# DLRM tower: start-up semaphores for the row-index and identity constants, in a raw five-engine kernel with a split last step

A Trainium2 kernel in raw Bass, reviewed for correctness before it was run.

## The reference

~~~python
import numpy as np
import jax
import jax.numpy as jnp
def _softmax(x, axis=-1):
    return jax.nn.softmax(x, axis=axis)
def _gelu(x):
    return jax.nn.gelu(x, approximate=True)
def _silu(x):
    return jax.nn.silu(x)
def _sigmoid(x):
    return jax.nn.sigmoid(x)
def _layernorm(x, axis=-1, eps=1e-05):
    m = jnp.mean(x, axis=axis, keepdims=True)
    v = jnp.var(x, axis=axis, keepdims=True)
    return (x - m) / jnp.sqrt(v + eps)
def _scatter_add(tgt, idx, src, axis=0):
    return tgt.at[idx].add(src)
def _segment_sum(src, seg, n):
    return jax.ops.segment_sum(src, seg, n)
kernel_name = 'mk_dlrm_tower_d1_rec_r8_702ea5'
def setup_inputs(seed: int=0):
    np.random.seed(seed)
    _w = jnp.asarray
    def _rec_inputs():
        import jax
        import jax.numpy as jnp
        _tk = jax.random.key(seed)
        ids = jnp.stack([jax.random.randint(jax.random.fold_in(_tk, 200 + f), (2048,), 0, v, jnp.int32) for f, v in enumerate([1250, 12500, 1250, 125000, 1250, 1250, 1000, 1000, 12500, 1000, 1000, 1000, 1000, 1250, 12500, 1000, 1000, 12500, 12500, 1000, 12500, 1250, 1000, 1250, 1250, 12500])], axis=1)
        tbl_0 = 0.05 * jax.random.normal(jax.random.fold_in(_tk, 500 + 0), (1250, 128), jnp.float32)
        tbl_1 = 0.05 * jax.random.normal(jax.random.fold_in(_tk, 500 + 1), (12500, 128), jnp.float32)
        tbl_2 = 0.05 * jax.random.normal(jax.random.fold_in(_tk, 500 + 2), (1250, 128), jnp.float32)
        tbl_3 = 0.05 * jax.random.normal(jax.random.fold_in(_tk, 500 + 3), (125000, 128), jnp.float32)
        tbl_4 = 0.05 * jax.random.normal(jax.random.fold_in(_tk, 500 + 4), (1250, 128), jnp.float32)
        tbl_5 = 0.05 * jax.random.normal(jax.random.fold_in(_tk, 500 + 5), (1250, 128), jnp.float32)
        tbl_6 = 0.05 * jax.random.normal(jax.random.fold_in(_tk, 500 + 6), (1000, 128), jnp.float32)
        tbl_7 = 0.05 * jax.random.normal(jax.random.fold_in(_tk, 500 + 7), (1000, 128), jnp.float32)
        tbl_8 = 0.05 * jax.random.normal(jax.random.fold_in(_tk, 500 + 8), (12500, 128), jnp.float32)
        tbl_9 = 0.05 * jax.random.normal(jax.random.fold_in(_tk, 500 + 9), (1000, 128), jnp.float32)
        tbl_10 = 0.05 * jax.random.normal(jax.random.fold_in(_tk, 500 + 10), (1000, 128), jnp.float32)
        tbl_11 = 0.05 * jax.random.normal(jax.random.fold_in(_tk, 500 + 11), (1000, 128), jnp.float32)
        tbl_12 = 0.05 * jax.random.normal(jax.random.fold_in(_tk, 500 + 12), (1000, 128), jnp.float32)
        tbl_13 = 0.05 * jax.random.normal(jax.random.fold_in(_tk, 500 + 13), (1250, 128), jnp.float32)
        tbl_14 = 0.05 * jax.random.normal(jax.random.fold_in(_tk, 500 + 14), (12500, 128), jnp.float32)
        tbl_15 = 0.05 * jax.random.normal(jax.random.fold_in(_tk, 500 + 15), (1000, 128), jnp.float32)
        tbl_16 = 0.05 * jax.random.normal(jax.random.fold_in(_tk, 500 + 16), (1000, 128), jnp.float32)
        tbl_17 = 0.05 * jax.random.normal(jax.random.fold_in(_tk, 500 + 17), (12500, 128), jnp.float32)
        tbl_18 = 0.05 * jax.random.normal(jax.random.fold_in(_tk, 500 + 18), (12500, 128), jnp.float32)
        tbl_19 = 0.05 * jax.random.normal(jax.random.fold_in(_tk, 500 + 19), (1000, 128), jnp.float32)
        tbl_20 = 0.05 * jax.random.normal(jax.random.fold_in(_tk, 500 + 20), (12500, 128), jnp.float32)
        tbl_21 = 0.05 * jax.random.normal(jax.random.fold_in(_tk, 500 + 21), (1250, 128), jnp.float32)
        tbl_22 = 0.05 * jax.random.normal(jax.random.fold_in(_tk, 500 + 22), (1000, 128), jnp.float32)
        tbl_23 = 0.05 * jax.random.normal(jax.random.fold_in(_tk, 500 + 23), (1250, 128), jnp.float32)
        tbl_24 = 0.05 * jax.random.normal(jax.random.fold_in(_tk, 500 + 24), (1250, 128), jnp.float32)
        tbl_25 = 0.05 * jax.random.normal(jax.random.fold_in(_tk, 500 + 25), (12500, 128), jnp.float32)
        _rk = jax.random.fold_in(_tk, 7)
        r_dense_x = -0.000514642 + 1.00011 * jax.random.normal(jax.random.fold_in(_rk, 101), (2048, 128), jnp.float32)
        W_top1 = 0.0456912 * jax.random.normal(jax.random.fold_in(_tk, 801), (479, 512), jnp.float32)
        W_top2 = 0.0441942 * jax.random.normal(jax.random.fold_in(_tk, 802), (512, 256), jnp.float32)
        W_top3 = 0.0625 * jax.random.normal(jax.random.fold_in(_tk, 803), (256, 1), jnp.float32)
        b_top1 = jnp.zeros((512,), jnp.float32)
        b_top2 = jnp.zeros((256,), jnp.float32)
        return (r_dense_x, ids, tbl_0, tbl_1, tbl_2, tbl_3, tbl_4, tbl_5, tbl_6, tbl_7, tbl_8, tbl_9, tbl_10, tbl_11, tbl_12, tbl_13, tbl_14, tbl_15, tbl_16, tbl_17, tbl_18, tbl_19, tbl_20, tbl_21, tbl_22, tbl_23, tbl_24, tbl_25, W_top1, b_top1, W_top2, b_top2, W_top3)
    r_dense_x, ids, tbl_0, tbl_1, tbl_2, tbl_3, tbl_4, tbl_5, tbl_6, tbl_7, tbl_8, tbl_9, tbl_10, tbl_11, tbl_12, tbl_13, tbl_14, tbl_15, tbl_16, tbl_17, tbl_18, tbl_19, tbl_20, tbl_21, tbl_22, tbl_23, tbl_24, tbl_25, W_top1, b_top1, W_top2, b_top2, W_top3 = _rec_inputs()
    def _L0_rec_setup():
        import jax, jax.numpy as jnp
        import numpy as np
        F = 26
        D = 128
        B = 2048
        _TRIU_I, _TRIU_J = np.triu_indices(F + 1, k=1)
        _TRIU_I = jnp.asarray(_TRIU_I)
        _TRIU_J = jnp.asarray(_TRIU_J)
        key = jax.random.key(seed)
        k1, k2 = jax.random.split(key)
        sparse_x = jax.random.normal(k1, (B, F, D), dtype=jnp.float32)
        dense_x = jax.random.normal(k2, (B, D), dtype=jnp.float32)
        return {'sparse_x': sparse_x, 'dense_x': dense_x}
    _L0_rec_all = _L0_rec_setup()
    _L0_rec_in = {k: v for k, v in _L0_rec_all.items() if k in ()}
    del _L0_rec_all
    return {'r_dense_x': r_dense_x, 'ids': ids, 'tbl_0': tbl_0, 'tbl_1': tbl_1, 'tbl_2': tbl_2, 'tbl_3': tbl_3, 'tbl_4': tbl_4, 'tbl_5': tbl_5, 'tbl_6': tbl_6, 'tbl_7': tbl_7, 'tbl_8': tbl_8, 'tbl_9': tbl_9, 'tbl_10': tbl_10, 'tbl_11': tbl_11, 'tbl_12': tbl_12, 'tbl_13': tbl_13, 'tbl_14': tbl_14, 'tbl_15': tbl_15, 'tbl_16': tbl_16, 'tbl_17': tbl_17, 'tbl_18': tbl_18, 'tbl_19': tbl_19, 'tbl_20': tbl_20, 'tbl_21': tbl_21, 'tbl_22': tbl_22, 'tbl_23': tbl_23, 'tbl_24': tbl_24, 'tbl_25': tbl_25, 'W_top1': W_top1, 'b_top1': b_top1, 'W_top2': W_top2, 'b_top2': b_top2, 'W_top3': W_top3}
def reference(r_dense_x, ids, tbl_0, tbl_1, tbl_2, tbl_3, tbl_4, tbl_5, tbl_6, tbl_7, tbl_8, tbl_9, tbl_10, tbl_11, tbl_12, tbl_13, tbl_14, tbl_15, tbl_16, tbl_17, tbl_18, tbl_19, tbl_20, tbl_21, tbl_22, tbl_23, tbl_24, tbl_25, W_top1, b_top1, W_top2, b_top2, W_top3):
    import jax
    import jax.numpy as jnp
    def _L0_rec_ref(sparse_x, dense_x):
        import jax, jax.numpy as jnp
        import numpy as np
        F = 26
        D = 128
        B = 2048
        _TRIU_I, _TRIU_J = np.triu_indices(F + 1, k=1)
        _TRIU_I = jnp.asarray(_TRIU_I)
        _TRIU_J = jnp.asarray(_TRIU_J)
        combined = jnp.concatenate([sparse_x, dense_x[:, None, :]], axis=1)
        interact = jnp.einsum('bfd,bgd->bfg', combined, combined)
        return interact[:, _TRIU_I, _TRIU_J]
    e = jnp.stack([tbl_0[ids[:, 0]], tbl_1[ids[:, 1]], tbl_2[ids[:, 2]], tbl_3[ids[:, 3]], tbl_4[ids[:, 4]], tbl_5[ids[:, 5]], tbl_6[ids[:, 6]], tbl_7[ids[:, 7]], tbl_8[ids[:, 8]], tbl_9[ids[:, 9]], tbl_10[ids[:, 10]], tbl_11[ids[:, 11]], tbl_12[ids[:, 12]], tbl_13[ids[:, 13]], tbl_14[ids[:, 14]], tbl_15[ids[:, 15]], tbl_16[ids[:, 16]], tbl_17[ids[:, 17]], tbl_18[ids[:, 18]], tbl_19[ids[:, 19]], tbl_20[ids[:, 20]], tbl_21[ids[:, 21]], tbl_22[ids[:, 22]], tbl_23[ids[:, 23]], tbl_24[ids[:, 24]], tbl_25[ids[:, 25]]], axis=1)
    z = _L0_rec_ref(e, r_dense_x)
    z = z.reshape(z.shape[0], -1)
    h = jnp.concatenate([z, r_dense_x], axis=1)
    h = jnp.maximum(h @ W_top1 + b_top1, 0.0)
    h = jnp.maximum(h @ W_top2 + b_top2, 0.0)
    y = h @ W_top3
    return y
_drawn_inputs = setup_inputs
def setup_inputs(seed=0):
    import zlib
    import numpy as np
    out = dict(_drawn_inputs(seed))
    spreads = {'b_top1': (0.0, 0.1), 'b_top2': (0.0, 0.1)}
    factors = {}
    for name, (base, spread) in spreads.items():
        noise = np.random.default_rng([zlib.crc32(name.encode()), seed]).standard_normal(out[name].shape)
        drawn = base * np.exp(spread * noise) if base else spread * noise
        out[name] = jnp.asarray(drawn.astype(out[name].dtype))
    for name, factor in factors.items():
        out[name] = (out[name] * factor).astype(out[name].dtype)
    return out
~~~

## The kernel before

This version failed with a semaphore race:

~~~text
SemaphoreRace: DVE (I-1818) waits for semaphore $100 consts_made >= 3, which can be met by DVE (I-1814) (incremented it to 3) and also by Pool (I-55) (incremented it to 4): on hardware the wait may pass after either.
~~~

~~~python
from contextlib import ExitStack
import concourse.bass as bass
from concourse import mybir
F32 = mybir.dt.float32
F32R = mybir.dt.float32r
I32 = mybir.dt.int32
I16 = mybir.dt.int16
ALU = mybir.AluOpType
ACT = mybir.ActivationFunctionType
B, D, F = 2048, 128, 26
NF = F + 1
H1, H2 = 512, 256
P = 128
TILE = P
STEP = 2 * TILE
TILES, STEPS = B // TILE, B // STEP
N1, N2 = H1 // P, H2 // P
OH_FIELDS = (6, 7, 9, 10, 11, 12, 15, 16, 19, 22)
OH_ROWS = 1000
NOH = len(OH_FIELDS)
KT = -(-OH_ROWS // P)
KB = 1
UNIT = 2
UNITS = NOH // UNIT
FILLS = KT // KB
BUFS = 12
GATHERED = tuple(f for f in range(F) if f not in OH_FIELDS)
NG = len(GATHERED)
NV = NG + 1
SLOT_OF = (F,) + GATHERED + OH_FIELDS
QF = 4
QUADS = [range(a, a + QF) for a in range(1, NV, QF)]
NQ = len(QUADS)
assert NOH % UNIT == 0 and KT % KB == 0 and NG % QF == 0
S4, SM, HALF_P = 4, 2, 64
GROUPS = TILE // S4
BANKG = 8
GBANKS = GROUPS // BANKG
GCOLS = SM * NF
DQ, DB = 4, 3
LAST_D = DQ * DB + 1
LAST_N = NF // DB
KZ = DQ * NF + LAST_N
ROW_J = NF + LAST_D
Z_DMAS = DQ + DB
WRAP = NF - LAST_D
TURN_DMAS = 2 * S4
assert NF * (NF - 1) // 2 == NF * LAST_D and LAST_N * DB == NF and KZ <= P
def chunk_rows(k):
    return min(P, OH_ROWS - P * k)
def tower_kernel(nc, x, ids_g, ids_oh, gathered, oh_tables, w1_pairs, w1_dense, w2, w3, b1, b2, out):
    ctx = ExitStack()
    with ctx:
        sb = lambda name, shape, dt=F32: ctx.enter_context(nc.sbuf_tensor(name, shape, dt))
        ps = lambda name, shape: ctx.enter_context(nc.psum_tensor(name, shape, F32))
        sem = lambda name: ctx.enter_context(nc.semaphore(name))
        ident = sb("ident", [P, P])
        row_i = sb("row_i", [P, KT], I32)
        row_of = sb("row_of", [P, KT])
        tab = sb("tab", [P, NOH, 2, KT, D], F32R)
        w1_sb = sb("w1_sb", [P, DB + 1, H1])
        w2_sb = sb("w2_sb", [P, N1, H2])
        w3_sb = sb("w3_sb", [P, N2])
        b1_sb = sb("b1_sb", [P, N1])
        b2_sb = sb("b2_sb", [P, N2])
        idx = sb("idx", [P, TILES, NG], I32)
        xs = [sb(f"xs{e}", [P, STEP]) for e in range(2)]
        rows = [sb(f"rows{u}", [P, NG, D]) for u in range(2)]
        ids_b = sb("ids_b", [P, NOH, STEP], I16)
        onehot = [sb(f"onehot{r}", [P, KB, UNIT, STEP], F32R) for r in range(BUFS)]
        emb = [sb(f"emb{e}", [P, STEP, NF]) for e in range(2)]
        gram = sb("gram", [P, SM, NF, GROUPS])
        z = [sb(f"z{e}", [P, 2, S4, DB, GROUPS]) for e in range(2)]
        h1 = sb("h1", [P, N1, STEP])
        h2 = sb("h2", [P, N2, STEP])
        y_sb = sb("y_sb", [HALF_P + 1, TILE])
        turn = [nc.dram_tensor(f"turn{u}", (S4 * NF, ROW_J * GROUPS), F32) for u in range(2)]
        ps_t = [ps(f"ps_t{i}", [P, QF, TILE]) for i in range(2)]
        ps_g = [ps(f"ps_g{i}", [P, 512]) for i in range(2)]
        ps_o = [ps(f"ps_o{i}", [P, UNIT, STEP]) for i in range(2)]
        ps_l = [ps(f"ps_l{i}", [P, 2, STEP]) for i in range(2)]
        consts_made = sem("consts_made")
        small_in = sem("small_in")
        idx_in = [sem(f"idx_in{i}") for i in range(2)]
        ids_in = [sem(f"ids_in{o}") for o in range(UNITS)]
        x_in = [sem(f"x_in{u}") for u in range(2)]
        x_kept = sem("x_kept")
        rows_in = [[sem(f"rows_in{u}_{k}") for k in range(NQ)] for u in range(2)]
        chunk_in = [sem(f"chunk_in{r}") for r in range(13)]
        chunk_h = sem("chunk_h")
        chunk_l = sem("chunk_l")
        gram_zeroed = sem("gram_zeroed")
        onehot_made = sem("onehot_made")
        onehot_used = sem("onehot_used")
        unit_kept = sem("unit_kept")
        quad_turned = sem("quad_turned")
        quad_kept = sem("quad_kept")
        gram_done = sem("gram_done")
        gram_kept = [sem(f"gram_kept{h}") for h in range(2)]
        turn_out = [sem(f"turn_out{u}") for u in range(2)]
        z_in = [sem(f"z_in{u}") for u in range(2)]
        weights_in = sem("weights_in")
        w1_done = sem("w1_done")
        w1_tail = sem("w1_tail")
        h1_made = sem("h1_made")
        w2_done = sem("w2_done")
        h2_made = sem("h2_made")
        w3_done = sem("w3_done")
        y_made = sem("y_made")
        y_out = sem("y_out")
        block = ctx.enter_context(nc.Block())
        f32 = lambda ap: ap.bitcast(F32)
        stage = emb[1][:].rearrange("p a b -> p (a b)")
        NSTAGE = 13
        chunks = []
        for n in range(NOH):
            for ks in (range(0, KT // 2), range(KT // 2, KT)):
                chunks.append((n, ks))
        NCHUNKS = len(chunks)
        LOADS = [sum(1 for k in ks if chunk_rows(k) < P) + 1 for n, ks in chunks]
        def stage_of(c):
            return stage[:, 512 * (c % NSTAGE):512 * (c % NSTAGE + 1)]
        def chunk_count(c):
            return 16 * sum(LOADS[b] for b in range(c + 1) if b % NSTAGE == c % NSTAGE)
        def chunk_parts(c):
            n, ks = chunks[c]
            at = stage_of(c)
            full = [k for k in ks if chunk_rows(k) == P]
            at = at.rearrange("p (k d) -> p k d", d=D)
            a, b = full[0], full[-1] + 1
            pieces = [(oh_tables[n][P * a:P * b, :].rearrange("(k p) d -> p k d", p=P), at[:, 0:b - a, :],
                       tab[:, n, 0, a:b, :], tab[:, n, 1, a:b, :])]
            for k in ks:
                r = chunk_rows(k)
                if r < P:
                    pieces.append((oh_tables[n][P * k:P * k + r, :], at[0:r, k - a, :],
                                   tab[0:r, n, 0, k, :], tab[0:r, n, 1, k, :]))
            return pieces
        def unit_at(t, o):
            return t * UNITS + o
        def fill_at(t, o, h):
            return (t * UNITS + o) * FILLS + h
        def quad_at(tile, k):
            return tile * NQ + k
        def by_vector(e, a, b, c0, c1):
            return emb[e][:, c0:c1, a:b]
        def x_of(t):
            return emb[t % 2][:].rearrange("p (u g s) f -> p u s g f", u=2, s=S4)[:, :, :, :, 0]
        def strip_at(s):
            return HALF_P * (s // SM) + NF * (s % SM), s % SM
        def strip_out(u, s):
            p, c = strip_at(s)
            to = turn[u].ap().rearrange("(s i) n -> s i n", s=S4)
            own = gram[p:p + NF, c].rearrange("p j g -> p (j g)")
            wrap = gram[p + WRAP:p + NF, c].rearrange("p j g -> p (j g)")
            return [(own, to[s, :, 0:NF * GROUPS]), (wrap[:, 0:LAST_D * GROUPS], to[s, WRAP:, NF * GROUPS:])]
        def z_back(tile):
            row = ROW_J * GROUPS
            u, e = tile % 2, tile // 2 % 2
            to = z[e][:, u].rearrange("p s d g -> p s (d g)")
            return [(bass.AP(turn[u], (DB * q + 1) * GROUPS, [[row + GROUPS, NF], [NF * row, S4], [1, DB * GROUPS]]),
                     to[NF * q:NF * (q + 1), :, :]) for q in range(DQ)] + [
                    (bass.AP(turn[u], LAST_D * GROUPS + LAST_N * blk * (row + GROUPS),
                             [[row + GROUPS, LAST_N], [NF * row, S4], [1, GROUPS]]),
                     z[e][DQ * NF:KZ, u, :, blk, :]) for blk in range(DB)]
        def tail_chunk(u, n):
            if u == 0:
                return ps_o[0][:].rearrange("p a b -> p (a b)")[:, TILE * n:TILE * (n + 1)]
            return (ps_o[1], ps_t[0])[n // 2][:, n % 2, 0:TILE]
        def gram_of(h):
            return gram[0:P].rearrange("p s j g -> p (s j) g")[:, :, BANKG * h:BANKG * (h + 1)]
        def products_of(h):
            return ps_g[h % 2][0:P, 0:BANKG * GCOLS].rearrange("p (g c) -> p c g", c=GCOLS)
        @block.gpsimd
        def _(pool):
            nc.gpsimd.memset(ident[:], 0.0).then_inc(consts_made, 1)
            nc.gpsimd.iota(row_i[:], pattern=[[P, KT]], base=0, channel_multiplier=1).then_inc(consts_made, 1)
            pool.wait_ge(consts_made, 2)
            nc.gpsimd.affine_select(out=ident[:], in_=ident[:], compare_op=ALU.not_equal, fill=1.0, base=0,
                                    pattern=[[-1, P]], channel_multiplier=1).then_inc(consts_made, 1)
            def gather(tile):
                u = tile % 2
                if tile < 2:
                    pool.wait_ge(idx_in[tile], 16)
                for k, slots in enumerate(QUADS):
                    if tile >= 2:
                        pool.wait_ge(quad_turned, quad_at(tile - 2, k) + 1)
                    for v in slots:
                        nc.gpsimd.indirect_dma_start(
                            out=rows[u][:, v - 1, :], out_offset=None, in_=gathered[GATHERED.index(SLOT_OF[v])],
                            in_offset=bass.IndirectOffsetOnAxis(ap=idx[:, tile, v - 1:v], axis=0),
                        ).then_inc(rows_in[u][k], 16)
            for tile in range(TILES):
                gather(tile)
        @block.sync
        def _(sp):
            def load_x(t):
                if t >= 2:
                    sp.wait_ge(w1_done, 2 * (t - 1))
                sp.dma_start(xs[t % 2][:], x[t]).then_inc(x_in[t % 2], 16)
            def load_ids(t, o):
                if t:
                    sp.wait_ge(onehot_made, fill_at(t - 1, o, FILLS - 1) + 1)
                fs = slice(UNIT * o, UNIT * (o + 1))
                sp.dma_start(ids_b[:, fs, :], ids_oh[t, fs, :].partition_broadcast(P)).then_inc(ids_in[o], 16)
            def load_chunk(c):
                if c >= NSTAGE:
                    sp.wait_ge(chunk_l, c - NSTAGE + 1)
                for src, at, _, _ in chunk_parts(c):
                    sp.dma_start(at, src).then_inc(chunk_in[c % NSTAGE], 16)
            def load_weights():
                sp.dma_start(w1_sb[0:KZ, 0:DB, :], w1_pairs).then_inc(weights_in, 16)
                sp.dma_start(w1_sb[:, DB, :], w1_dense).then_inc(weights_in, 16)
                sp.dma_start(w2_sb[:], w2).then_inc(weights_in, 16)
            def spread(tile):
                u = tile % 2
                for h in range(2):
                    sp.wait_ge(gram_kept[h], GBANKS // 2 * (tile + 1))
                if tile >= 2:
                    sp.wait_ge(z_in[u], Z_DMAS * 16 * (tile // 2))
                for s in range(S4 // 2 if tile == TILES - 1 else S4):
                    for src, to in strip_out(u, s):
                        sp.dma_start(to, src).then_inc(turn_out[u], 16)
            def fetch_z(tile):
                u = tile % 2
                t = tile // 2
                if t >= 2:
                    sp.wait_ge(w1_done, 2 * (t - 1))
                sp.wait_ge(turn_out[u], TURN_DMAS * 16 * (tile // 2 + 1))
                for src, to in z_back(tile)[:DQ] if tile == TILES - 1 else z_back(tile):
                    sp.dma_start(to, src).then_inc(z_in[u], 16)
            def store_y(t):
                sp.wait_ge(y_made, t + 1)
                for u in range(2):
                    sp.dma_start(out.rearrange("b o -> o b")[:, STEP * t + TILE * u:STEP * t + TILE * (u + 1)],
                                 y_sb[HALF_P * u:HALF_P * u + 1, :]).then_inc(y_out, 16)
            def store_tail(u):
                sp.wait_ge(y_made, STEPS + u)
                a = STEP * (STEPS - 1) + TILE * u
                sp.dma_start(out.rearrange("b o -> o b")[:, a:a + TILE], y_sb[HALF_P * u:HALF_P * u + 1, :]).then_inc(y_out, 16)
            sp.dma_start(idx[:, 0, :], ids_g[:, 0, :]).then_inc(idx_in[0], 16)
            for c in range(4):
                load_chunk(c)
            sp.dma_start(idx[:, 1:, :], ids_g[:, 1:, :]).then_inc(idx_in[1], 16)
            load_x(0)
            for c in range(4, NCHUNKS):
                load_chunk(c)
            load_x(1)
            load_weights()
            for o in range(UNITS):
                load_ids(1, o)
            spread(0)
            fetch_z(0)
            for o in range(UNITS):
                load_ids(2, o)
            for t in range(1, STEPS):
                spread(2 * t - 1)
                fetch_z(2 * t - 1)
                if t + 2 < STEPS:
                    load_ids(t + 2, 0)
                    load_ids(t + 2, 1)
                    load_ids(t + 2, 2)
                spread(2 * t)
                fetch_z(2 * t)
                if t + 1 < STEPS:
                    load_x(t + 1)
                if t + 2 < STEPS:
                    load_ids(t + 2, 3)
                    load_ids(t + 2, 4)
                if t + 1 < STEPS:
                    store_y(t - 1)
            spread(TILES - 1)
            fetch_z(TILES - 1)
            store_y(STEPS - 2)
            store_tail(0)
            store_tail(1)
            sp.wait_ge(y_out, 32 * STEPS)
        @block.scalar
        def _(act):
            def chunk(c):
                act.wait_ge(chunk_in[c % NSTAGE], chunk_count(c))
                for _, at, hi, _ in chunk_parts(c):
                    last = nc.scalar.copy(hi, at)
                last.then_inc(chunk_h, 1)
            def keep_unit(t, o):
                n = unit_at(t, o)
                act.wait_ge(onehot_used, fill_at(t, o, FILLS - 1) + 1)
                a = NV + UNIT * o
                nc.scalar.copy(by_vector(t % 2, a, a + UNIT, 0, STEP), ps_o[n % 2][:].rearrange("p f b -> p b f")).then_inc(unit_kept, 1)
            def keep_quad(tile, k):
                m = quad_at(tile, k)
                a, b = QUADS[k][0], QUADS[k][-1] + 1
                cols = TILE * (tile % 2)
                act.wait_ge(quad_turned, m + 1)
                nc.scalar.copy(by_vector(tile // 2 % 2, a, b, cols, cols + TILE), ps_t[m % 2][:, 0:b - a, :].rearrange("p f b -> p b f")
                               ).then_inc(quad_kept, 1)
            def keep_gram(tile):
                if tile:
                    act.wait_ge(turn_out[(tile - 1) % 2], TURN_DMAS * 16 * ((tile + 1) // 2))
                for h in range(1, GBANKS, 2):
                    act.wait_ge(gram_done, GBANKS * tile + h + 1)
                    nc.scalar.copy(gram_of(h), products_of(h)).then_inc(gram_kept[h % 2], 1)
            def layer1(t, bank):
                act.wait_ge(w1_done, 2 * t + bank + 1)
                for i in range(2):
                    n = 2 * bank + i
                    nc.scalar.activation(h1[:, n, :], ps_l[bank][:, i, :], ACT.Relu, bias=b1_sb[:, n:n + 1]
                                         ).then_inc(h1_made, 1)
            def layer2(t):
                act.wait_ge(w2_done, t + 1)
                if t:
                    act.wait_ge(w3_done, t)
                for n in range(N2):
                    last = nc.scalar.activation(h2[:, n, :], ps_l[0][:, n, :], ACT.Relu, bias=b2_sb[:, n:n + 1])
                last.then_inc(h2_made, 1)
            def tail_layer1(u):
                for half in range(2):
                    act.wait_ge(w1_tail, 2 * u + half + 1)
                    for n in range(2 * half, 2 * half + 2):
                        nc.scalar.activation(h1[:, n, TILE * u:TILE * (u + 1)], tail_chunk(u, n), ACT.Relu,
                                             bias=b1_sb[:, n:n + 1]).then_inc(h1_made, 1)
            def tail_layer2(u):
                act.wait_ge(w2_done, STEPS + u)
                act.wait_ge(w3_done, STEPS - 1 + u)
                for n in range(N2):
                    last = nc.scalar.activation(h2[:, n, TILE * u:TILE * (u + 1)], ps_l[0][:, n, TILE * u:TILE * (u + 1)],
                                                ACT.Relu, bias=b2_sb[:, n:n + 1])
                last.then_inc(h2_made, 1)
            def keep_x(t):
                act.wait_ge(x_in[t % 2], 16 * (t // 2 + 1))
                nc.scalar.copy(x_of(t), xs[t % 2][:].rearrange("p (u s g) -> p u s g", s=S4, g=GROUPS)).then_inc(x_kept, 1)
            for o in range(UNITS):
                fs = slice(UNIT * o, UNIT * (o + 1))
                act.dma_start(ids_b[:, fs, :], ids_oh[0, fs, :].partition_broadcast(P)).then_inc(ids_in[o], 16)
            for dst, src in ((b1_sb, b1), (b2_sb, b2), (w3_sb, w3)):
                act.dma_start(dst[:], src).then_inc(small_in, 16)
            def chunks_to(a, b):
                for c in range(a, b):
                    chunk(c)
            chunks_to(0, 6)
            keep_x(0)
            chunks_to(6, 10)
            keep_unit(0, 0)
            keep_quad(0, 0)
            chunks_to(10, 14)
            keep_unit(0, 1)
            keep_quad(0, 1)
            chunks_to(14, 17)
            keep_quad(0, 2)
            keep_unit(0, 2)
            chunks_to(17, NCHUNKS)
            keep_quad(0, 3)
            keep_unit(0, 3)
            keep_quad(1, 0)
            keep_unit(0, 4)
            keep_gram(0)
            keep_quad(1, 1)
            act.wait_ge(chunk_l, NCHUNKS)
            keep_unit(1, 0)
            keep_unit(1, 1)
            keep_quad(1, 2)
            keep_unit(1, 2)
            keep_quad(1, 3)
            keep_unit(1, 3)
            keep_unit(1, 4)
            keep_gram(1)
            act.wait_ge(small_in, 48)
            for t in range(1, STEPS - 1):
                a, b = 2 * t, 2 * t + 1
                keep_x(t)
                keep_quad(a, 0)
                keep_unit(t + 1, 0)
                keep_quad(a, 1)
                keep_unit(t + 1, 1)
                keep_quad(a, 2)
                keep_unit(t + 1, 2)
                keep_quad(a, 3)
                layer1(t - 1, 0)
                keep_gram(a)
                keep_quad(b, 0)
                layer1(t - 1, 1)
                keep_quad(b, 1)
                keep_unit(t + 1, 3)
                keep_quad(b, 2)
                layer2(t - 1)
                keep_unit(t + 1, 4)
                keep_quad(b, 3)
                keep_gram(b)
            t, a, b = STEPS - 1, TILES - 2, TILES - 1
            keep_x(t)
            for k in range(NQ):
                keep_quad(a, k)
            keep_gram(a)
            layer1(t - 1, 0)
            layer1(t - 1, 1)
            keep_quad(b, 0)
            keep_quad(b, 1)
            layer2(t - 1)
            keep_quad(b, 2)
            tail_layer1(0)
            keep_quad(b, 3)
            keep_gram(b)
            for h in range(2):
                act.wait_ge(gram_kept[h], GBANKS // 2 * TILES)
            act.wait_ge(z_in[1], Z_DMAS * 16 * (STEPS - 1))
            for s in range(S4 // 2, S4):
                for src, to in strip_out(1, s):
                    act.dma_start(to, src).then_inc(turn_out[1], 16)
            act.wait_ge(w1_done, 2 * (t - 1))
            act.wait_ge(turn_out[1], TURN_DMAS * 16 * STEPS)
            for src, to in z_back(TILES - 1)[DQ:]:
                act.dma_start(to, src).then_inc(z_in[1], 16)
            tail_layer2(0)
            tail_layer1(1)
            tail_layer2(1)
        @block.vector
        def _(dve):
            def chunk(c):
                dve.wait_ge(chunk_h, c + 1)
                for _, at, hi, lo in chunk_parts(c):
                    last = nc.vector.tensor_tensor(lo, at, f32(hi), ALU.subtract)
                last.then_inc(chunk_l, 1)
            def make(t, o, h):
                n = fill_at(t, o, h)
                if h == 0:
                    dve.wait_ge(ids_in[o], 16 * t + 16)
                if n >= BUFS:
                    dve.wait_ge(onehot_used, n - BUFS + 1)
                for i in range(KB):
                    k = KB * h + i
                    r = chunk_rows(k)
                    last = nc.vector.tensor_scalar(onehot[n % BUFS][0:r, i], ids_b[0:r, UNIT * o:UNIT * (o + 1), :],
                                                   row_of[0:r, k:k + 1], None, ALU.is_equal)
                last.then_inc(onehot_made, 1)
            def makes(t, first, end):
                if t < STEPS:
                    for n in range(first, end):
                        make(t, n // FILLS, n % FILLS)
            def keep_gram(tile):
                if tile:
                    dve.wait_ge(turn_out[(tile - 1) % 2], TURN_DMAS * 16 * ((tile + 1) // 2))
                for h in range(0, GBANKS, 2):
                    dve.wait_ge(gram_done, GBANKS * tile + h + 1)
                    nc.vector.tensor_copy(gram_of(h), products_of(h)).then_inc(gram_kept[h % 2], 1)
            def keep_y(t):
                dve.wait_ge(w3_done, t + 1)
                if t:
                    dve.wait_ge(y_out, 32 * t)
                for u in range(2):
                    last = by_item(u)
                last.then_inc(y_made, 1)
            def by_item(u):
                p = HALF_P * u
                return nc.vector.tensor_copy(y_sb[p:p + 1, :].rearrange("p (g s) -> p s g", s=S4),
                                             ps_l[1][p:p + 1, 0, 0:TILE].rearrange("p (s g) -> p s g", s=S4))
            def keep_tail(u):
                dve.wait_ge(w3_done, STEPS + u)
                if u == 0:
                    dve.wait_ge(y_out, 32 * (STEPS - 1))
                by_item(u).then_inc(y_made, 1)
            dve.wait_ge(consts_made, 2)
            nc.vector.tensor_copy(row_of[:], row_i[:]).then_inc(consts_made, 1)
            for i in range(2):
                nc.vector.memset(ps_g[i][:], 0.0).then_inc(gram_zeroed, 1)
            dve.wait_ge(consts_made, 3)
            per = NCHUNKS // UNITS
            ALL = UNITS * FILLS
            makes(0, 0, FILLS)
            for c in range(per):
                chunk(c)
            for c in range(per, NCHUNKS):
                n = FILLS // per * c
                makes(0, n, n + FILLS // per)
                chunk(c)
            makes(1, 0, BUFS)
            keep_gram(0)
            makes(1, BUFS, ALL)
            makes(2, 0, BUFS)
            keep_gram(1)
            for t in range(1, STEPS - 1):
                a, b = 2 * t, 2 * t + 1
                makes(t + 1, BUFS, 3 * FILLS + BUFS)
                keep_gram(a)
                makes(t + 1, 3 * FILLS + BUFS, ALL)
                makes(t + 2, 0, BUFS)
                keep_y(t - 1)
                keep_gram(b)
            t, a, b = STEPS - 1, TILES - 2, TILES - 1
            keep_gram(a)
            keep_gram(b)
            keep_y(t - 1)
            keep_tail(0)
            keep_tail(1)
        @block.tensor
        def _(pe):
            def unit(t, o):
                n = unit_at(t, o)
                if n >= 2:
                    pe.wait_ge(unit_kept, n - 1)
                if t == 0:
                    pe.wait_ge(chunk_l, 2 * UNIT * (o + 1))
                for h in range(FILLS):
                    m = fill_at(t, o, h)
                    pe.wait_ge(onehot_made, m + 1)
                    for i in range(KB):
                        k = KB * h + i
                        r = chunk_rows(k)
                        for j in range(UNIT):
                            for part in range(2):
                                last = nc.tensor.matmul(
                                    ps_o[n % 2][:, j, :], tab[0:r, UNIT * o + j, part, k, :],
                                    onehot[m % BUFS][0:r, i, j, :], start=(k, j, part) == (0, 0, 0),
                                    stop=(k, j, part) == (KT - 1, UNIT - 1, 1), skip_group_check=True)
                    last.then_inc(onehot_used, 1)
            def quad(tile, k):
                u, m = tile % 2, quad_at(tile, k)
                if m >= 2:
                    pe.wait_ge(quad_kept, m - 1)
                pe.wait_ge(rows_in[u][k], 16 * QF * (tile // 2 + 1))
                for i, v in enumerate(QUADS[k]):
                    last = nc.tensor.transpose(ps_t[m % 2][:, i, :], rows[u][:, v - 1, :], ident[:])
                last.then_inc(quad_turned, 1)
            def products(tile):
                t, cols = tile // 2, TILE * (tile % 2)
                pe.wait_ge(quad_kept, quad_at(tile, NQ - 1) + 1)
                pe.wait_ge(unit_kept, unit_at(t, UNITS - 1) + 1)
                pe.wait_ge(x_kept, t + 1)
                for h in range(GBANKS):
                    if tile or h >= 2:
                        pe.wait_ge(gram_kept[h % 2], (GBANKS * tile + h) // 2)
                    for g in range(BANKG):
                        b = cols + S4 * (BANKG * h + g)
                        for q in range(S4 // SM):
                            v = emb[t % 2][:, b + SM * q:b + SM * (q + 1), :].rearrange("p b f -> p (b f)")
                            last = nc.tensor.matmul(ps_g[h % 2][HALF_P * q:HALF_P * q + GCOLS, GCOLS * g:GCOLS * (g + 1)],
                                                    v, v, start=True, stop=True)
                    last.then_inc(gram_done, 1)
            def w1_part(n, blk):
                return w1_sb[0:P if blk == DB else KZ, blk, P * n:P * (n + 1)]
            def z_part(t, blk, a, b):
                return z[t % 2][0:KZ, a:b, :, blk, :].rearrange("p u s g -> p (u s) g")
            def layer1(t, bank):
                if bank == 0:
                    for u in range(2):
                        pe.wait_ge(z_in[u], Z_DMAS * 16 * (t + 1))
                    if t:
                        pe.wait_ge(h2_made, t)
                    else:
                        pe.wait_ge(weights_in, 48)
                elif t:
                    pe.wait_ge(y_made, t)
                for i in range(2):
                    for blk in range(DB):
                        nc.tensor.matmul(ps_l[bank][:, i, :], w1_part(2 * bank + i, blk), z_part(t, blk, 0, 2),
                                         start=blk == 0, stop=False)
                    last = nc.tensor.matmul(ps_l[bank][:, i, :], w1_part(2 * bank + i, DB), xs[t % 2][:],
                                            start=False, stop=True)
                last.then_inc(w1_done, 1)
            def tail_x(u):
                for n in range(N1):
                    nc.tensor.matmul(tail_chunk(u, n), w1_part(n, DB), xs[(STEPS - 1) % 2][:, TILE * u:TILE * (u + 1)],
                                     start=True, stop=False, skip_group_check=True)
            def tail_z(u):
                pe.wait_ge(z_in[u], Z_DMAS * 16 * STEPS)
                for n in range(N1):
                    for blk in range(DB):
                        last = nc.tensor.matmul(tail_chunk(u, n), w1_part(n, blk), z_part(STEPS - 1, blk, u, u + 1),
                                                start=False, stop=blk == DB - 1, skip_group_check=True)
                    if n % 2:
                        last.then_inc(w1_tail, 1)
            def layer2(t):
                for c in range(N1):
                    pe.wait_ge(h1_made, N1 * t + max(c + 1, 2))
                    for n in range(N2):
                        last = nc.tensor.matmul(ps_l[0][:, n, :], w2_sb[:, c, P * n:P * (n + 1)], h1[:, c, :],
                                                start=(c, n) == (0, 0), stop=(c, n) == (N1 - 1, N2 - 1),
                                                skip_group_check=True)
                last.then_inc(w2_done, 1)
            def tail_layer2(u):
                pe.wait_ge(h2_made, STEPS - 1 + u)
                cols = slice(TILE * u, TILE * (u + 1))
                for c in range(N1):
                    pe.wait_ge(h1_made, N1 * (STEPS - 1 + u) + c + 1)
                    for n in range(N2):
                        last = nc.tensor.matmul(ps_l[0][:, n, cols], w2_sb[:, c, P * n:P * (n + 1)], h1[:, c, cols],
                                                start=(c, n) == (0, 0), stop=(c, n) == (N1 - 1, N2 - 1),
                                                skip_group_check=True)
                last.then_inc(w2_done, 1)
            def outputs(us):
                for n in range(N2):
                    for u in us:
                        last = nc.tensor.matmul(ps_l[1][HALF_P * u:HALF_P * u + 1, 0, 0:TILE], w3_sb[:, n:n + 1],
                                                h2[:, n, TILE * u:TILE * (u + 1)], start=n == 0, stop=n == N2 - 1,
                                                skip_group_check=True)
                last.then_inc(w3_done, 1)
            def layer3(t):
                pe.wait_ge(h2_made, t + 1)
                outputs(range(2))
            def tail_layer3(u):
                pe.wait_ge(h2_made, STEPS + u)
                pe.wait_ge(y_made, STEPS - 1 + u)
                outputs([u])
            pe.wait_ge(consts_made, 4)
            pe.wait_ge(gram_zeroed, 2)
            unit(0, 0)
            quad(0, 0)
            unit(0, 1)
            quad(0, 1)
            quad(0, 2)
            unit(0, 2)
            quad(0, 3)
            unit(0, 3)
            quad(1, 0)
            unit(0, 4)
            products(0)
            quad(1, 1)
            unit(1, 0)
            unit(1, 1)
            quad(1, 2)
            unit(1, 2)
            quad(1, 3)
            unit(1, 3)
            unit(1, 4)
            products(1)
            pe.wait_ge(small_in, 48)
            for t in range(1, STEPS - 1):
                a, b = 2 * t, 2 * t + 1
                quad(a, 0)
                unit(t + 1, 0)
                quad(a, 1)
                unit(t + 1, 1)
                quad(a, 2)
                unit(t + 1, 2)
                quad(a, 3)
                layer1(t - 1, 0)
                products(a)
                quad(b, 0)
                layer1(t - 1, 1)
                quad(b, 1)
                unit(t + 1, 3)
                quad(b, 2)
                layer2(t - 1)
                unit(t + 1, 4)
                quad(b, 3)
                layer3(t - 1)
                products(b)
            t, a, b = STEPS - 1, TILES - 2, TILES - 1
            for k in range(NQ):
                quad(a, k)
            products(a)
            layer1(t - 1, 0)
            layer1(t - 1, 1)
            quad(b, 0)
            quad(b, 1)
            layer2(t - 1)
            tail_x(0)
            quad(b, 2)
            layer3(t - 1)
            tail_z(0)
            quad(b, 3)
            products(b)
            tail_x(1)
            tail_layer2(0)
            tail_layer3(0)
            tail_z(1)
            tail_layer2(1)
            tail_layer3(1)
def kernel(**inputs):
    import numpy as np
    import concourse.bacc as bacc
    from concourse.bass_utils import run_bass_kernel_spmd
    arrays = {name: np.ascontiguousarray(a) for name, a in inputs.items()}
    ids = arrays.pop("ids")
    assert ids.dtype == np.int32 and max(OH_ROWS, 1) < 1 << 15
    low = ids.view(np.int16).reshape(B, F, 2)[:, list(OH_FIELDS), 0]
    arrays["ids_oh"] = np.ascontiguousarray(low.reshape(STEPS, STEP, NOH).transpose(0, 2, 1))
    arrays["ids_g"] = np.ascontiguousarray(ids[:, list(GATHERED)].reshape(TILES, P, NG).transpose(1, 0, 2))
    x = arrays.pop("r_dense_x").reshape(STEPS, 2, GROUPS, S4, D)
    arrays["x"] = np.ascontiguousarray(x.transpose(0, 4, 1, 3, 2).reshape(STEPS, D, STEP))
    w1 = arrays.pop("W_top1")
    pairs = NF * (NF - 1) // 2
    row = np.zeros((NF, NF), np.int64)
    a, b = np.triu_indices(NF, k=1)
    row[a, b] = row[b, a] = np.arange(pairs)
    vec = np.array(SLOT_OF)
    laid = np.zeros((KZ, DB, H1), w1.dtype)
    for blk in range(DB):
        for q in range(DQ):
            i = np.arange(NF)
            laid[q * NF + i, blk] = w1[row[vec[i], vec[(i + DB * q + blk + 1) % NF]]]
        i = LAST_N * blk + np.arange(LAST_N)
        laid[DQ * NF:, blk] = w1[row[vec[i], vec[(i + LAST_D) % NF]]]
    arrays["w1_pairs"] = laid
    arrays["w1_dense"] = np.ascontiguousarray(w1[pairs:])
    arrays["w2"] = np.ascontiguousarray(arrays.pop("W_top2").reshape(N1, P, H2).transpose(1, 0, 2))
    arrays["w3"] = np.ascontiguousarray(arrays.pop("W_top3").reshape(N2, P).T)
    arrays["b1"] = np.ascontiguousarray(arrays.pop("b_top1").reshape(N1, P).T)
    arrays["b2"] = np.ascontiguousarray(arrays.pop("b_top2").reshape(N2, P).T)
    nc = bacc.Bacc("TRN2", target_bir_lowering=False, num_devices=1, dynamic_dma_scratch_size=8192)
    ap = {name: nc.dram_tensor(name, a.shape, mybir.dt.from_np(a.dtype), kind="ExternalInput").ap()
          for name, a in arrays.items()}
    out = nc.dram_tensor("y", (B, 1), F32, kind="ExternalOutput").ap()
    tower_kernel(nc, ap["x"], ap["ids_g"], ap["ids_oh"], [ap[f"tbl_{f}"] for f in GATHERED],
                 [ap[f"tbl_{f}"] for f in OH_FIELDS], ap["w1_pairs"], ap["w1_dense"],
                 ap["w2"], ap["w3"], ap["b1"], ap["b2"], out)
    return run_bass_kernel_spmd(nc, [arrays], core_ids=[0]).results[0]["y"]
~~~

## The change

The change gives the float copy of the row indices its own semaphore, `row_made`. `consts_made` is then raised by Pool alone, and the tensor engine waits for its third count. Vector can start building one-hot matrices as soon as `row_of` is ready, while Pool finishes the identity matrix. The rest of the kernel stays as it was: gathers and one-hot lookups, pairwise products turned through DRAM, three dense layers, and a last step split into halves to shorten the tail.

~~~diff
--- before.py
+++ after.py
@@ -79,8 +79,9 @@
         ps_g = [ps(f"ps_g{i}", [P, 512]) for i in range(2)]
         ps_o = [ps(f"ps_o{i}", [P, UNIT, STEP]) for i in range(2)]
         ps_l = [ps(f"ps_l{i}", [P, 2, STEP]) for i in range(2)]
         consts_made = sem("consts_made")
+        row_made = sem("row_made")
         small_in = sem("small_in")
         idx_in = [sem(f"idx_in{i}") for i in range(2)]
         ids_in = [sem(f"ids_in{o}") for o in range(UNITS)]
         x_in = [sem(f"x_in{u}") for u in range(2)]
@@ -458,12 +459,12 @@
                 if u == 0:
                     dve.wait_ge(y_out, 32 * (STEPS - 1))
                 by_item(u).then_inc(y_made, 1)
             dve.wait_ge(consts_made, 2)
-            nc.vector.tensor_copy(row_of[:], row_i[:]).then_inc(consts_made, 1)
+            nc.vector.tensor_copy(row_of[:], row_i[:]).then_inc(row_made, 1)
             for i in range(2):
                 nc.vector.memset(ps_g[i][:], 0.0).then_inc(gram_zeroed, 1)
-            dve.wait_ge(consts_made, 3)
+            dve.wait_ge(row_made, 1)
             per = NCHUNKS // UNITS
             ALL = UNITS * FILLS
             makes(0, 0, FILLS)
             for c in range(per):
@@ -599,9 +600,9 @@
             def tail_layer3(u):
                 pe.wait_ge(h2_made, STEPS + u)
                 pe.wait_ge(y_made, STEPS - 1 + u)
                 outputs([u])
-            pe.wait_ge(consts_made, 4)
+            pe.wait_ge(consts_made, 3)
             pe.wait_ge(gram_zeroed, 2)
             unit(0, 0)
             quad(0, 0)
             unit(0, 1)
~~~

## The check

The check is the build for the chip, then a run in the instruction-level simulator with its race detector on. The run must end, and the outputs must be finite and agree with the reference within bounds. The ways it can end:

A. it passes
B. a data race: two accesses to the same memory (SBUF, PSUM or DRAM) that nothing orders, a PSUM bank conflict among them
C. a semaphore race: a wait that different increments can meet, or an increment or clear that is not ordered with a wait and can change what the wait sees
D. deadlock or hang: instructions wait on each other for ever, whether the build finds the cycle, the simulator stops, or the run times out
E. NaN or inf turns up in an output or on the way
F. wrong values: finite, but they differ from the reference by more than the check allows
G. a read of memory that was never written or still holds another tile's data, or an access out of bounds
H. the build refuses the kernel: no space, an operand or instruction that the hardware rules do not allow, or a check of the builder such as low-precision accumulation
I. the chip stops the program with an error

## The review, before the run

**Changed lines.** Pool raises `consts_made` at memset (1), iota (2) and, after `pool.wait_ge(consts_made, 2)`, affine_select (3). Vector waits for 2 and then waits on its own copy through `row_made` 1. PE waits for 3, which only affine_select can supply. The reported ambiguity is gone, and `row_of` and `ident` are ordered before use. Nothing after start-up was vouched for by the earlier failed run.

**Checked and found safe**
- SBUF use is about 218,976 bytes per partition. With 8 KiB of DMA scratch that is under 224 KiB. PSUM is exactly eight banks.
- Staging in `emb[1]`: 13 × 512 ≤ 6912 columns. Reloads wait on `chunk_l`, and `act.wait_ge(chunk_l, NCHUNKS)` precedes the first `keep_unit(1, 0)`.
- One-hot ring: fills run 0..319 in order on both engines, and `onehot_used >= n - 11` protects 12 buffers. Tracing start-up, fill 44 needs `unit(0,4)`, which needs chunk 20. Vector has already made that chunk, so there is no cycle.
- `ids_b`, `xs`, `rows` and `idx`: each reload waits for the last reader, and the per-slot semaphores stay ordered.
- `gram`/`turn`/`z`: 8 turn DMAs and 7 z DMAs per tile. Tile 15 splits 4+4 and 4+3 over SP and ACT, and the totals 1024 and 896 match. Wrap rows 14..26 cover every j ≥ 27 that is read.
- `ps_g`: even groups are read by Vector and odd ones by ACT. PE waits for `(GBANKS*tile+h)//2`. The padding partitions are zeroed first.
- `ps_l`: layer 2 waits for both activations of bank 0. Layer 1 bank 1 waits for `y_made`. `tail_layer2(1)` and `tail_layer3(1)` wait for the previous half's reader.
- `y_out` reaches 7·32 + 32 = 256, the final wait.

**Least trusted: the last step's layer 1**
`tail_chunk(0, n)` puts all four 128-column chunks in `ps_o[0]`, which is one 2 KiB bank.

1. *Bank sharing.* `tail_z(0)` raises `w1_tail` after n = 1 (`if n % 2: last.then_inc(w1_tail, 1)`). PE then goes straight on to n = 2 and 3 in the same bank. `tail_layer1(0)` waits only for `w1_tail >= 1` and activates from columns 0..255 of that bank on all partitions. No wait separates ACT's reads from PE's next six matmuls.

   The columns are disjoint. The Trainium skill's page "PSUM — Partial Sum Buffer" states that a PE write and an ACT read of one bank and quadrant collide even at different columns. ACT's work ahead of this wait is short (`layer2(6)`, `keep_quad(15,2)`), so it should already be waiting, and the overlap is real in time too. The second tile avoids this, because its pairs sit in `ps_o[1]` and `ps_t[0]`.

2. *Written bits.* `tail_x` issues `start=True, stop=False` for every n. The same page says a start clears the bits of the whole bank on the quadrants written. After n = 3 only the last chunk's bits remain set. In `tail_z(0)` the first `start=False` matmul therefore overwrites chunks 0, 1 and 2, and their dense part is lost. For u = 1, chunks 0 and 2 lose theirs.

   `unit` and `layer2` set start once per bank and depend on that bank-wide clear, so both idioms cannot be right. `skip_group_check=True` silences the group check. The dense term has a standard deviation of about 0.0457·√128 ≈ 0.52 per hidden unit, against about 0.13 from the dense–embedding products. The last 256 rows would be clearly wrong.

Both faults sit in the same few lines. A bank-aware race detector stops at the first during the run. If it tracks bytes only, the final comparison meets the second. One repair is start only on the first matmul of each bank, and either one `w1_tail` signal for u = 0 after all four chunks or a second bank.

Chances: A 0.18, B 0.42, C 0.03, D 0.02, E 0.01, F 0.31, G 0.01, H 0.01, I 0.01.

Forecast: B

## The result

The version failed with a data race.

~~~text
PsumBankConflict: PSUM bank conflict (core 0): Activation READ(ps_o0) and the earlier PE WRITE(ps_o0) both use PSUM bank 4, partitions 0-31, and nothing orders them: the earlier instruction is PE instruction #2704 and engine Activation is only synchronized with PE instructions through #2698. Two engines may not access one 2048-byte PSUM bank within the same 32-partition quadrant at the same time, reads included and whether or not their bytes overlap (here partitions 0-127 on PE and 0-127 on Activation): the bank is one single-ported RAM per partition and the hardware does not arbitrate. On trn2 the NEFF runs to completion and NRT reports TRAINIUM_NC_ERROR_TYPE_PSUM_COLLISION (NRT_EXEC_COMPLETED_WITH_ERR, code 1004), a colliding read can return corrupted data and a colliding Activation or DVE write is mostly dropped; measured for every pairing of a PE write, an Activation read or write and a DVE read or write in one block, clean across quadrants and across banks. Order the two with a semaphore wait, or put them on different banks. (neuron-cc's scheduler fences such pairs, in a pass concourse does not run; Tile serializes the accesses to each PSUM bank.)
Prior Instruction I-6008 :  PE Matmult out=[dt.float32@ps_o0_set+384:[[512, 128], [1, 128]]] in=[dt.float32@z1_set+64:[[768, 117], [96, 4], [1, 32]], dt.float32@w1_sb_set+1408:[[2048, 117], [1, 128]]] start_tensor_calc=False stop_tensor_calc=True tile_size=(128, 128) tile_position=(0, 0)  update:S[w1_tail]++1
Current Instruction I-1773 : ACT Activation wait:S[w1_tail]>=1 out=[dt.float32@h1_set:[[1024, 128], [1, 128]]] in=[dt.float32@ps_o0_set:[[512, 128], [1, 128]], dt.float32@b1_sb_set:[[4, 128], [1, 1]], 1, 0] func=ActivationFunctionType.Relu  update:S[h1_made]++1
~~~

## The repair

A later version passed the same check. Against the failing version:

~~~diff
--- before.py
+++ after.py
@@ -316,7 +316,7 @@
                 last.then_inc(h2_made, 1)
             def tail_layer1(u):
                 for half in range(2):
-                    act.wait_ge(w1_tail, 2 * u + half + 1)
+                    act.wait_ge(w1_tail, 2 * u + (half if u else 1) + 1)
                     for n in range(2 * half, 2 * half + 2):
                         nc.scalar.activation(h1[:, n, TILE * u:TILE * (u + 1)], tail_chunk(u, n), ACT.Relu,
                                              bias=b1_sb[:, n:n + 1]).then_inc(h1_made, 1)
@@ -560,7 +560,7 @@
             def tail_x(u):
                 for n in range(N1):
                     nc.tensor.matmul(tail_chunk(u, n), w1_part(n, DB), xs[(STEPS - 1) % 2][:, TILE * u:TILE * (u + 1)],
-                                     start=True, stop=False, skip_group_check=True)
+                                     start=n == 0 or (u, n) == (1, 2), stop=False, skip_group_check=True)
             def tail_z(u):
                 pe.wait_ge(z_in[u], Z_DMAS * 16 * STEPS)
                 for n in range(N1):
~~~

## Which parts matter

Each of these was run through the same check:

- only the part of the repair at lines 319 to 319 (from `act.wait_ge(w1_tail, 2 * u + half + 1)`) of the failing version: gave wrong values ("output 0 (2048, 1): relative error 2.541e-01 (under 2e-2 is asked for); farthest at (1795, 0): 0.025946613401174545 for 0.4583430290222168")
- only the part of the repair at lines 563 to 563 (from `start=True, stop=False, skip_group_check=True)`) of the failing version: failed with a data race, as before

## Why

The fault lies in the last step's first layer, in lines the change did not touch. For `u == 0`, `tail_chunk` returns `ps_o[0][:].rearrange("p a b -> p (a b)")[:, TILE * n:TILE * (n + 1)]`. The four chunks are 4 × 128 fp32 columns, which is 2048 bytes, exactly one PSUM bank.

`tail_z(0)` issues three matmuls for each n and raises `w1_tail` under `if n % 2: last.then_inc(w1_tail, 1)`. The first increment comes after n = 1 and the second after n = 3, with no wait between them. On the other side, `tail_layer1(0)` has `act.wait_ge(w1_tail, 2 * u + half + 1)`, which is 1 for half 0. ACT may then read chunk 0 while PE still has n = 2 and n = 3 to write in the same bank.

The message's numbers fit. ACT is synchronized with PE through #2698, and the conflicting write is #2704. The difference is 6, which is two chunks times `DB = 3`. The write goes to `ps_o0_set+384`, the columns of n = 3. Its operands at `w1_sb_set+1408` (2·512 + 3·128) and `z1_set+64` (2·32) give blk = 2, so it is the last matmul of `tail_z(0)`. The read starts at column 0 of `ps_o0_set`. The columns are disjoint, but bank and quadrants are shared.

The repair at line 319 makes both halves of u = 0 wait for `2 * u + (half if u else 1) + 1`, which is 2. That count arrives only with the n = 3 increment, so all six later writes come before the read. This orders the two engines and does not merely silence the check. For u = 1 the waits stay 3 and 4. There the pairs sit in `ps_o[1]` and `ps_t[0]`, so the half-by-half signal is sound. PE reaches the second increment without needing anything ACT does after this wait, so the longer wait closes no cycle.

The repair at line 563 concerns a second fault, which the race hid. `tail_x` set `start=True` for every n. Each start clears the written bits of the whole bank on the quadrants written. After the four starts of u = 0 only chunk 3's bits remain set. In `tail_z(0)` the first `start=False` matmul on each of chunks 0 to 2 then overwrites that chunk and drops its dense part. By the same rule, u = 1 loses chunks 0 and 2.

`start=n == 0 or (u, n) == (1, 2)` leaves one start per bank. Later chunks find their bits clear, overwrite once and then accumulate.

The runs of the parts decide. With line 319 alone the race is gone, but the relative error is 2.541e-01, farthest at row 1795. That row is 1792 + 3, inside the first half of the last step. With line 563 alone the race stays as before, since no wait changes. Both lines are needed, one for each fault.

The `row_made` lines have nothing to do with either fault. They removed the start-up semaphore race, and the run then got far enough to meet this one. The evidence does not show which chunks held wrong sums, how far the rows of u = 1 were off, or what time the longer ACT wait costs.

## On a chip

Yes: the Trainium skill's page "PSUM — Partial Sum Buffer" says that a PE write and a ScalarE read in one bank and quadrant at the same moment raise `PSUM_COLLISION` even at disjoint columns, with colliding reads mostly wrong and the run ending in status 1004. Nothing in the code keeps the two apart, though no chip run is shown. The repeated starts would also do harm there, because the same page says that a cleared group overwrites its partial sum with no error raised.

## The review in hindsight

The review forecast B and named the pair of accesses that the tool reported. The deciding step was to map `tail_chunk(0, n)` to one 2 KiB bank and then ask what orders PE's later writes against ACT: "No wait separates ACT's reads from PE's next six matmuls." The tool's #2698 and #2704 give the same six.

It also did not let disjoint columns settle the matter, and it compared u = 1, whose pairs lie in separate banks.

Its second finding, the repeated starts, was confirmed by the run with only the wait repaired: wrong values, farthest at a row among the "last 256 rows". The repair it sketched for the starts, and the first of its two alternatives for the race, agree in effect with the one that passed.

## What to carry to other kernels

When several output chunks are packed into one PSUM bank, check the waits by bank and quadrant. A signal given after some chunks does not free them for another engine while PE still writes the rest in the same bank and quadrants. In the same place, count the `start=True` matmuls per bank and quadrant: a second start clears the bits of groups still open there, and `skip_group_check=True` leaves that to the final comparison. When a repair clears an early failure, review the code that the failed run never reached, since here two more faults stood behind it.
